# A change to a kernel

A Trainium2 kernel in raw Bass. Each change is traced through the code before it is run; then its result is given, and at the end why.

## The inputs

From the reference program:

~~~python
kernel_name = 'mk_adaln_d2_jaxref_r8_193ed4'
~~~

The reference program's inputs, by name, type and shape:

~~~text
L0_attn_x: float32 [4, 1024, 128]
L0_attn_Wk: float32 [128, 128]
L0_attn_bk: float32 [128]
L0_attn_Wv: float32 [128, 512]
L0_attn_bv: float32 [512]
L0_attn_Wf: float32 [512, 128]
L0_attn_bf: float32 [128]
L0_ffn_router_w: float32 [8, 128]
L0_ffn_router_bias: float32 [8]
L0_ffn_sw1: float32 [128, 256]
L0_ffn_sw3: float32 [128, 256]
L0_ffn_sw2: float32 [256, 128]
L0_ffn_ew1: float32 [8, 128, 128]
L0_ffn_ew2: float32 [8, 128, 128]
L0_c: float32 [4, 128]
L0_wmod: float32 [128, 768]
L1_attn_qkv_w: float32 [384, 128]
L1_attn_proj_w: float32 [128, 128]
L1_attn_proj_b: float32 [128]
L1_attn_curvature: float32 [1, 4, 1, 1]
L1_ffn_router_w: float32 [16, 128]
L1_ffn_bias: float32 [16]
L1_ffn_gate_w: float32 [16, 128, 128]
L1_ffn_up_w: float32 [16, 128, 128]
L1_ffn_down_w: float32 [16, 128, 128]
L1_ffn_sh_gate_w: float32 [128, 256]
L1_ffn_sh_up_w: float32 [128, 256]
L1_ffn_sh_down_w: float32 [256, 128]
L1_c: float32 [4, 128]
L1_wmod: float32 [128, 768]
~~~

## The kernel

This version passes the check below. Parts that the changes do not touch are left out, as marked.

~~~python
from contextlib import ExitStack
import numpy as np
import concourse.bass as bass
from concourse import mybir
P = 128
B, N, D = 4, 1024, 128
NT = N // P
CH = 512
NC = N // CH
HEADS, HD = 16, 8
# ... lines 11 to 16 stand in the diff
K_MAX, K_HYP = PAIRS + 3, PAIRS + 3 + 9
LN_EPS = 1e-5
MASK = -1e38
ARG_GAP = float(np.float32(1.0 + 1e-07) - np.float32(1.0))
# ... lines 21 to 24 left out
HEAD_ORDER = [12, 13, 14, 15, 4, 5, 10, 11, 0, 1, 2, 3, 6, 7, 8, 9]
F32, BF16 = mybir.dt.float32, mybir.dt.bfloat16
ALU, ACT, AX = mybir.AluOpType, mybir.ActivationFunctionType, mybir.AxisListType
STEPS = []
for _c in range(NC):
    for _kb in range(4 * (_c + 1)):
        _q0 = max(_c * CH, _kb * P)
        STEPS.append((_c, _kb, _q0, (_c + 1) * CH - _q0, _kb >= 4 * _c))
NS = len(STEPS)
PIECES = []
for _qb in range(NT):
    for _half in range(_qb // 4 + 1):
        _w = min(CH, (_qb + 1) * P - _half * CH)
        PIECES.append((_qb, _half * CH, _w, 2 * _qb + _half))
# ... lines 39 to 42 left out
def diagonals(g):
    return g // NS * sum(x[4] for x in STEPS) + sum(x[4] for x in STEPS[:g % NS])
def hyp_diagonals(k):
    return sum(STEPS[i // 2][4] for i in range(k))
# ... lines 47 to 52 left out
def piece_groups(l, u, chunks):
    groups = []
    for p, (qb, _, wd, _) in enumerate(PIECES):
        if qb // 4 in chunks:
            heads = max_heads(l, u)
            n = min(CH // wd, len(heads))
            groups += [(u, j, n, p) for j in heads[::n]]
# ... lines 60 to 62 left out
HYP_HALVES = 2 * NS
HYP_POS = [1 + k for k in range(HYP_HALVES)]
NOBODY = -1
def hyp_at(p):
    return HYP_POS.index(p) if p in HYP_POS else NOBODY
# ... lines 68 to 70 left out
STD_UNITS = (UNITS, UNITS - 1)
POSITIONS = (UNITS * NS, max(3 * NS, HYP_POS[-1] + 5) + 1)
# ... lines 73 to 83 left out
JOBS = [score_jobs(l) for l in range(2)]
# ... lines 85 to 89 left out
OUTS = [output_order(l) for l in range(2)]
def side_plan(l, more):
    plan = {p: [] for p in range(-1, POSITIONS[l] + 1)}
    def pieces(u, first, last, chunks=BOTH):
# ... lines 94 to 104 left out
    if l == 0:
# ... lines 106 to 110 left out
        for u in range(1, UNITS):
            first = NS * (u - 1)
# ... lines 113 to 143 left out
SIDE = {(l, more): side_plan(l, more) for l in range(2) for more in (False, True)}
# ... lines 145 to 169 left out
        self.first = [2 * NC + experts * c for c in range(NC)]
        self.last = [2 * NC + experts * (c + 1) - 1 for c in range(NC)]
# ... lines 172 to 175 left out
def adaln_kernel(nc, ins, out):
    with ExitStack() as ctx:
        def sb(name, shape, dt=F32):
            return ctx.enter_context(nc.sbuf_tensor(name, shape, dt))
        def sem(name):
            s = ctx.enter_context(nc.semaphore(name))
            loop_sems.append(s)
            return s
        loop_sems = []
        ps = ctx.enter_context(nc.psum_tensor("ps", [P, 8, CH], F32))
# ... lines 186 to 227 left out
        ones32 = sb("ones32", [P, 32])
# ... lines 229 to 243 left out
        pr = sb("pr", [P, 3, 4, CH])
        wb = sb("wb", [P, 2, 4, CH])
        osb = sb("osb", [P, 2, CH])
        rsb = sb("rsb", [P, 2, CH])
        on = sb("on", [P, UNITS, N])
# ... lines 249 to 255 left out
        wmod = [pr[:].rearrange("p a b c -> p (a b c)")[:, 6 * D * l:6 * D * (l + 1)] for l in range(2)]
# ... lines 257 to 259 left out
        gb = wb[:, 1]
        parts = wb[:].rearrange("p a b c -> p (a b c)").bitcast(BF16)[:, 0:6 * N].rearrange(
# ... lines 262 to 265 left out
        F = [wb[:, 1, 2:4].rearrange("p a n -> p (a n)"), on[:, 2, :]]
        squares = [rsb[:], pr[:, 0, 0:2]]
        cmpa = pr[:, 0].rearrange("p a b -> p (a b)")
# ... lines 269 to 272 left out
        def hyp_x(k):
            c, _, q0, wd, _ = STEPS[k // 2]
            return wb[:, 0, 2 * (k % 2):2 * (k % 2) + 2, q0 - c * CH:q0 - c * CH + wd]
        def hyp_z(b, k):
            c, _, q0, wd, _ = STEPS[k // 2]
# ... lines 278 to 283 stand in the diff
        tp = on[:, 3, CH + 256:CH + 256 + 96].bitcast(BF16).rearrange("p (t s i h) -> p t s i h", t=NT, s=2, i=3)
        tp9 = on[:, 1, 0:288].bitcast(BF16).rearrange("p (t s r) -> p t s r", t=NT, s=2)
        trow = [on[0:36, 3, 0:CH].bitcast(BF16), on[0:36, 2, 0:CH].bitcast(BF16)]
        nbc = on
# ... lines 288 to 290 left out
        gates_dram = nc.dram_tensor("gates_scratch", [2, NC, 16, CH], F32, kind="Internal").ap()
        qparts = nc.dram_tensor("qparts_scratch", [2, HD, 3, HEADS, N], BF16, kind="Internal").ap()
        kparts = nc.dram_tensor("kparts_scratch", [2, 3, HD, HEADS, N], BF16, kind="Internal").ap()
        s_first = ctx.enter_context(nc.semaphore("s_first"))
        s_late = ctx.enter_context(nc.semaphore("s_late"))
# ... lines 296 to 305 left out
        class Attn:
            def __init__(self, l):
                n = f"a{l}_"
# ... lines 309 to 314 left out
                self.ops = [sem(n + f"ops{u}") for u in range(UNITS)]
                self.maxrow = [sem(n + f"maxrow{u}") for u in range(UNITS)]
                self.side = sem(n + "side")
                self.side_out = sem(n + "side_out")
                self.nmp = sem(n + "nmp")
                self.scores = sem(n + "scores")
# ... lines 321 to 326 stand in the diff
                    self.on, self.gelu = sem(n + "on"), sem(n + "gelu")
                self.final = sem(n + "final")
                self.x = sem(n + "x")
        at = [Attn(0), Attn(1)]
        v_ones, tables = sem("v_ones"), sem("tables")
        gb_in = [sem(f"gb_in{r}") for r in range(4)]
        sq_ready, ss_ready, ss_cl = sem("sq_ready"), sem("ss_ready"), sem("ss_cl")
        norm_ready, factors, scaled = sem("norm_ready"), sem("factors"), sem("scaled")
        t_norms, t_col, t_sum, t_inv, t_chain, t_parts, t_ps, t_row, t_krow = (sem("t_" + n) for n in (
# ... lines 336 to 339 left out
        h_prod, h_arg, h_sq, h_root, h_sum, h_log, h_lin, h_score, h_sub, h_exp, h_cut, h_pv = (
            sem("h_" + n) for n in ("prod", "arg", "sq", "root", "sum", "log", "lin", "score", "sub", "exp", "cut",
                                    "pv"))
        y_turn, y_T = sem("y_turn"), sem("y_T")
        class FfnSems:
            def __init__(self, l):
                n = f"f{l}_"
# ... lines 347 to 356 left out
        x_for = [None, at[0].x, fs[0].x, None]
        def chunk(t, c):
            return t[:, c * CH:(c + 1) * CH]
        def tensor_program(pe, b):
            def turn_tiles(src, bank, done, first=None):
                for t in range(NT):
                    if first:
                        first(t)
# ... lines 365 to 367 left out
            def idle(bank, times):
                for _ in range(times):
# ... lines 370 to 380 left out
            def attention(l):
                a = at[l]
                more = b > 0 if l == 0 else b + 1 < B
# ... lines 384 to 392 left out
                if l:
# ... lines 394 to 401 left out
                    def head_sums(i, c):
                        pe.wait_ge(sq_ready, 2 * i + c + 1)
                        if i:
                            pe.wait_ge(a.proj_used, 3 + c)
                        pe.matmul(ps[:, (6 if i else 0) + c, :], w["heads8"][:], squares[i][:, c, :], start=True,
                                  stop=True).then_inc(ss_ready, 1)
# ... lines 408 to 442 left out
                def side_job(kind, g, what):
# ... lines 444 to 450 left out
                    if kind == "piece":
                        u, j0, heads, p = what
                        qb, k0, wd, _ = PIECES[p]
# ... lines 454 to 499 left out
                def take_banks():
# ... lines 501 to 509 left out
                    if n >= 2:
                        hyperbolic, i, pair = JOBS[l][n - 2]
                        if hyperbolic:
                            pe.wait_ge(h_arg, i + 1)
                        else:
                            pe.wait_ge(a.exps, 2 * i + pair + 1)
                    return 2 * (n % 2)
                def scores(g, extra):
                    u, s = divmod(g, NS)
                    c, kb, q0, wd, diag = STEPS[s]
                    k = K_MAX if has_max(l, u) else PAIRS
                    o0 = q0 - c * CH
# ... lines 522 to 526 left out
                    for pair in range(2):
                        bank = take_banks()
                        for j in range(2):
                            o = ps[:, bank + j, o0:o0 + wd]
                            mm = pe.matmul(o, kop[0:k, slot(l, u), 2 * pair + j, kb * P:(kb + 1) * P],
                                           qop[0:k, slot(l, u), 2 * pair + j, q0:q0 + wd], start=True, stop=True)
                            if j == 0 and extra and (pair or l == 0):
# ... lines 534 to 537 left out
                def hyp_scores(k):
                    c, kb, q0, wd, diag = STEPS[k // 2]
                    o0 = q0 - c * CH
# ... lines 541 to 543 left out
                    for j in range(2):
                        mm = pe.matmul(ps[:, bank + j, o0:o0 + wd],
                                       kop[0:K_HYP, slot(l, HYP_UNIT), 2 * (k % 2) + j, kb * P:(kb + 1) * P],
                                       qop[0:K_HYP, slot(l, HYP_UNIT), 2 * (k % 2) + j, q0:q0 + wd],
                                       start=True, stop=True)
                    mm.then_inc(h_prod, 1)
                def out_before(u, c):
                    same = [i for i, (_, v, d) in enumerate(OUTS[l]) if is_hyp(l, v) == is_hyp(l, u)
                            and (v, d) < (u, c)]
                    return max(same, default=-1) + 1
                def values(g, extra):
                    u, s = divmod(g, NS)
                    c, kb, q0, wd, diag = STEPS[s]
                    o0 = q0 - c * CH
                    last = kb == 4 * c + 3
                    if diag:
                        pe.wait_ge(a.cut, diagonals(g + 1))
                    else:
                        pe.wait_ge(a.exps, 2 * (g + 1))
                    if kb == 0:
                        if g == 0:
# ... lines 565 to 585 stand in the diff
                    if diag:
                        pe.wait_ge(h_cut, hyp_diagonals(k + 1))
                    else:
                        pe.wait_ge(h_exp, k + 1)
                    if kb == 0 and c and k % 2 == 0:
                        pe.wait_ge(a.o_out, out_before(HYP_UNIT, c))
                    z = hyp_z(b, k)
                    for i in range(2):
                        j = 2 * (k % 2) + i
                        h = 4 * HYP_UNIT + j
                        mm = pe.matmul(ps[32 * j:32 * j + 32, 5, o0:o0 + wd], vt[:, kb, 32 * h:32 * h + 32],
                                       z[:, i], start=kb == 0, stop=kb == 4 * c + 3, tile_position=(0, 32 * j))
                    mm.then_inc(h_pv, 1)
                def jobs_at(p):
                    return [x for x in SIDE[l, more][p] if x[1] is not None]
# ... lines 601 to 609 left out
                steps = STD_UNITS[l] * NS
                scores(0, [])
                for p in range(POSITIONS[l] + 1):
                    extra = jobs_at(p)
                    if p + 1 < steps:
# ... lines 615 to 620 stand in the diff
                        side_job(*x)
                    if l and hyp_at(p) != NOBODY:
                        hyp_scores(hyp_at(p))
                if l:
                    turns = [count("turn", (i, u, c)) for i, (_, u, c) in enumerate(OUTS[l])]
# ... lines 626 to 630 left out
                            mm.then_inc(y_turn, 1)
                    for c in range(NC):
                        pe.wait_ge(y_T, c + 1)
# ... lines 634 to 639 stand in the diff
                        pe.wait_ge(s_late, late)
                    for c in range(NC):
                        for u in range(UNITS):
                            pe.wait_ge(a.gelu, UNITS * c + u + 1)
                            mm = pe.matmul(ps[:, c, :], w["wf"][:, u, :], on[:, u, c * CH:(c + 1) * CH],
                                           start=u == 0, stop=u == UNITS - 1)
                        mm.then_inc(a.final, 1)
            def ffn(l, b, guest):
# ... lines 648 to 659 left out
                def up(i):
# ... lines 661 to 668 left out
                    elif i >= 2 and f.gated:
# ... lines 670 to 676 left out
                def down(i):
# ... lines 678 to 683 left out
                    pe.matmul(ps[:, c, :], wt, fh[:, i % 3, :], start=i < NC,
                              stop=i == f.last[c]).then_inc(g.down, 1)
# ... lines 686 to 701 left out
            first = Guest(attention(0))
# ... lines 703 to 710 left out
        def scalar_program(act, b):
# ... lines 712 to 726 left out
            def values_out():
                a = at[0]
# ... lines 729 to 732 left out
            def prepare():
                a = at[1]
                def square(i, c):
                    act.wait_ge(norm_ready, 2 * i + c + 1)
                    nc.scalar.activation(squares[i][:, c, :], chunk((on[:, 0, :], kT[:])[i], c),
                                         ACT.Square).then_inc(sq_ready, 1)
                def factor(i, c):
                    n = 2 * i + c
                    r = chunk(F[i], c)
                    act.wait_ge(ss_ready, n + 1)
# ... lines 743 to 755 left out
                nc.scalar.copy(tA, ps[:, 2, 0:64]).then_inc(t_col, 1)
# ... lines 757 to 772 left out
            def attention(l):
                a = at[l]
                more = l == 1 and b + 1 < B
                if l == 0:
                    exp_tables()
                def std0(c):
                    y = sd[:, 0, 4 * c:4 * c + 4]
                    act.wait_ge(ln_var[0], c + 1)
                    link(nc.scalar.activation(y, mv[:, 4 * c:4 * c + 4, 1], ACT.Ln, bias=consts[:, 0:1]))
# ... lines 782 to 788 stand in the diff
                    act.wait_ge(a.s_out, i + 1)
                    nc.scalar.activation(rsb[:, i % 2, :], rsb[:, i % 2, :], ACT.Exp, scale=-1.0).then_inc(a.rs, 1)
                def hyp_max_root(c):
                    z = nr[:, 0, :].rearrange("p (j q) -> p j q", q=NT)[:, :, 4 * c:4 * c + 4]
# ... lines 793 to 822 left out
                def std_exp(g):
                    u, s = divmod(g, NS)
                    c, kb, q0, wd, _ = STEPS[s]
                    o0 = q0 - c * CH
# ... lines 827 to 835 stand in the diff
                    hyp_max_root(0)
                    hyp_max(0)
                for p in range(POSITIONS[l]):
                    if p < steps:
                        std_exp(p)
                    if l:
                        if hyp_at(p - 4) != NOBODY:
                            hyp_exp(hyp_at(p - 4))
                        if hyp_at(p - 3) != NOBODY:
                            hyp_score(hyp_at(p - 3))
                        if hyp_at(p - 2) != NOBODY:
                            hyp_log(hyp_at(p - 2))
                        if hyp_at(p - 1) != NOBODY:
                            hyp_root(hyp_at(p - 1))
                        if ("maxima", None, (HYP_UNIT, (1,))) in SIDE[l, more][p]:
                            hyp_max_root(1)
                        if ("maxima1", None, (HYP_UNIT, (1,))) in SIDE[l, more][p]:
                            hyp_max(1)
                        for c in range(NC):
                            if ("stats0", None, (c,)) in SIDE[l, more][p]:
# ... lines 856 to 864 stand in the diff
                    for c in range(NC):
                        for u in range(UNITS):
                            act.wait_ge(a.on, NC * u + c + 1)
# ... lines 868 to 873 left out
            def ffn(l, guest):
# ... lines 875 to 879 left out
                for i, (kind, e, c) in enumerate(f.work):
# ... lines 881 to 887 left out
                    elif i >= 3:
# ... lines 889 to 895 left out
            first = Guest(values_out()) if b < B else nobody
            if b:
                layer_norm(3, b - 1)
                ffn(1, first)
            first.until(LAST)
# ... lines 901 to 908 left out
        def vector_program(dve, b):
# ... lines 910 to 914 left out
            def rstd(n, c):
# ... lines 916 to 918 left out
                link(nc.vector.scalar_tensor_tensor(out=z, in0=v, scalar=LN_EPS, in1=z, op0=ALU.add,
# ... lines 920 to 943 left out
            def operand_parts(l, first, p, src, r):
                done = at[l].parts
                nc.vector.tensor_copy(p[:, 0, :], src).then_inc(done, 1)
                dve.wait_ge(done, first + 1)
                link(nc.vector.tensor_tensor(r, src, p[:, 0, :], ALU.subtract))
                nc.vector.tensor_copy(p[:, 1, :], r).then_inc(done, 1)
                dve.wait_ge(done, first + 2)
                nc.vector.tensor_tensor(p[:, 2, :], r, p[:, 1, :], ALU.subtract).then_inc(done, 1)
                dve.wait_ge(done, first + 3)
            def prepare():
                a = at[1]
                q0 = on[:, 0, :]
                dsts = (q0, kT[:])
                dve.wait_ge(tables, 32)
                for i in range(2):
                    for c in range(NC):
# ... lines 960 to 964 left out
                        nc.vector.tensor_tensor(chunk(dsts[i], c), chunk(dsts[i], c), chunk(tmp, c),
                                                ALU.add).then_inc(norm_ready, 1)
# ... lines 967 to 976 left out
            def attention(l):
                a = at[l]
                more = b > 0 if l == 0 else b + 1 < B
# ... lines 980 to 1012 left out
                def hyp_maxima_sum(c):
                    z = of_hyp(nr[:, 0, :], c)
                    dve.wait_ge(hyp_s, 2 * c + 1)
                    nc.vector.tensor_tensor(z, z, of_hyp(nr[:, 1, :], c), ALU.add).then_inc(hyp_mx, 1)
# ... lines 1017 to 1022 left out
                def side_job(kind, g, what):
# ... lines 1024 to 1052 left out
                    if kind == "piece":
                        u, j0, heads, p = what
                        qb, k0, wd, col = PIECES[p]
                        ins_ = nc.vector.tensor_reduce(
                            mx[:, nth(l, u) % 2, j0:j0 + heads, qb, col % 2],
                            ps[:, bank, 0:heads * wd].rearrange("p (j n) -> p j n", j=heads), AX.X, ALU.max,
                            negate=True)
                    elif kind == "max":
# ... lines 1061 to 1070 left out
                    elif kind == "out":
# ... lines 1072 to 1075 left out
                    elif kind == "xT":
                        ins_ = nc.vector.tensor_copy(chunk(xT(b + 1), what[0]), ps[:, bank, :])
                    elif kind == "hT":
                        ins_ = nc.vector.tensor_scalar(chunk(hT(b + 1), what[0]), ps[:, bank, :],
                                                       mod[:, 0, 1, b + 1:b + 2], mod[:, 0, 0, b + 1:b + 2],
                                                       ALU.mult, ALU.add)
                    elif kind == "kp":
                        ins_ = nc.vector.tensor_scalar(chunk(kin, what[0]), ps[:, bank, :], cols[:, C_BK:C_BK + 1],
                                                       None, ALU.add)
                    else:
# ... lines 1086 to 1090 left out
                        y = kT[:].rearrange("p (t u j e) -> p t u j e", t=NT, u=UNITS, j=4)
# ... lines 1092 to 1095 left out
                def outputs_out(i):
                    _, u, c = OUTS[l][i]
                    if is_hyp(l, u):
                        dve.wait_ge(h_pv, 2 * (4 + 8 * c))
                    else:
                        dve.wait_ge(a.pv, NS * u + 4 + 8 * c)
                    if i >= 2:
                        if l:
                            dve.wait_ge(a.side, count("turn", (i - 2,) + OUTS[l][i - 2][1:]))
# ... lines 1105 to 1110 stand in the diff
                    bank = 2 * (JOBS[l].index((True, k, k % 2)) % 2)
                    if k >= 2:
                        dve.wait_ge(h_sum, k - 1)
                    dve.wait_ge(h_prod, k + 1)
                    nc.vector.tensor_scalar(hyp_x(k), ps[:, bank:bank + 2, o0:o0 + wd], -1.0, ARG_GAP, ALU.mult,
# ... lines 1116 to 1119 left out
                    nc.vector.scalar_tensor_tensor(out=hyp_z(b, k), in0=hyp_x(k), scalar=2.0, in1=hyp_x(k), op0=ALU.add,
                                                   op1=ALU.mult).then_inc(h_sq, 1)
                def hyp_shift(k):
                    c, kb, q0, wd, _ = STEPS[k // 2]
# ... lines 1124 to 1126 left out
                    nc.vector.tensor_tensor(z, z, nbc[:, j0:j0 + 2, q0:q0 + wd], ALU.add).then_inc(h_sub, 1)
                if l == 0:
# ... lines 1129 to 1132 left out
                    for kind, n, what in SIDE[l, more][-1]:
# ... lines 1134 to 1136 left out
                else:
                    for x in SIDE[l, more][-1]:
                        side_job(*x)
                for p in range(POSITIONS[l] + 1):
                    for i in range(len(OUTS[l])):
                        if OUTS[l][i][0] == p:
                            outputs_out(i)
# ... lines 1144 to 1154 stand in the diff
                for c in range(NC):
                    dve.wait_ge(a.final, c + 1)
                    y, res = ps[:, (2 if l else 0) + c, :], chunk(xT(b), c)
                    if l == 0:
                        if b:
                            dve.wait_ge(x_done, 32)
                        link(nc.vector.scalar_tensor_tensor(out=chunk(tmp, c), in0=y, scalar=cols[:, C_BF:C_BF + 1],
                                                            in1=chunk(hT(b), c), op0=ALU.add, op1=ALU.add))
                        nc.vector.scalar_tensor_tensor(out=res, in0=chunk(tmp, c), scalar=mod[:, l, j, b:b + 1],
                                                       in1=res, op0=ALU.mult, op1=ALU.add).then_inc(a.x, 1)
                    else:
                        link(nc.vector.tensor_scalar(chunk(tmp, c), y, cols[:, C_PB:C_PB + 1], None, ALU.add))
                        nc.vector.scalar_tensor_tensor(out=res, in0=chunk(tmp, c), scalar=mod[:, l, j, b:b + 1],
                                                       in1=res, op0=ALU.mult, op1=ALU.add).then_inc(a.x, 1)
            def top(dst, src, t_, T, E, k):
# ... lines 1170 to 1174 left out
                nc.vector.tensor_reduce(dst, a4, AX.X, ALU.add)
                link(nc.vector.tensor_reduce(t_, a4.rearrange("p t e f -> p t f e"), AX.X, ALU.add))
                link(nc.vector.tensor_tensor(dst, dst, t_, ALU.subtract))
                link(nc.vector.tensor_tensor(dst, dst, w["after"][:, 16 - E:16].unsqueeze(1).broadcast_to([P, T, E]),
                                             ALU.add))
                link(nc.vector.tensor_scalar(dst, dst, k - 0.5, None, ALU.is_lt))
            def route(l, c, stage):
                f, g = FFN[l], fs[l]
                E, T = f.experts, 4
                tiles = slice(T * c, T * c + T)
# ... lines 1185 to 1191 left out
                if stage == 0:
                    dve.wait_ge(g.score, 1)
                    link(nc.vector.tensor_scalar(s, s, 1.0, None, ALU.add))
                    link(nc.vector.reciprocal(s, s))
                    link(nc.vector.tensor_tensor(sb_, s, w[f"rbias{l}"][:].unsqueeze(1).broadcast_to([P, T, E]),
                                                 ALU.add))
                    if l:
# ... lines 1199 to 1205 left out
                        link(nc.vector.tensor_tensor(lg[:, 3, tiles, 0:4], z[:, :, :, 0], z[:, :, :, 1], ALU.add))
                elif stage == 1:
# ... lines 1208 to 1227 left out
                else:
# ... lines 1229 to 1232 left out
                    if l:
                        link(nc.vector.tensor_tensor(t0, t0, wide(rc), ALU.mult))
                        last = nc.vector.tensor_scalar(t0, t0, 2.5, None, ALU.mult)
                    else:
# ... lines 1237 to 1241 left out
                        last = nc.vector.tensor_tensor(t0, t0, m, ALU.add)
                    last.then_inc(g.parts, 1)
            def ffn(l, b, guest):
                f, g = FFN[l], fs[l]
                def update(c):
                    dve.wait_ge(g.down, f.last[c] + 1)
                    nc.vector.scalar_tensor_tensor(out=chunk(xT(b), c), in0=ps[:, c, :], scalar=mod[:, l, 5, b:b + 1],
                                                   in1=chunk(xT(b), c), op0=ALU.mult, op1=ALU.add).then_inc(g.x, 1)
# ... lines 1250 to 1252 left out
                for i, (kind, e, c) in enumerate(f.work):
# ... lines 1254 to 1270 left out
                    if i - f.first[0] < 4:
                        route(l, 1, i - f.first[0])
                    if i == f.last[0] + 2:
# ... lines 1274 to 1278 left out
            first = Guest(attention(0)) if b < B else nobody
            if b:
                layer_norm(3)
                first.until(-2)
                ffn(1, b - 1, first)
            first.until(LAST + 1)
# ... lines 1285 to 1297 left out
        def pool_program(pool, b):
            chain = [0]
            def products(l):
                f, g = FFN[l], fs[l]
                for i, (kind, e, c) in enumerate(f.work):
# ... lines 1303 to 1308 left out
                    elif f.gated:
# ... lines 1310 to 1312 left out
                        pool.wait_ge(g.down, i - 2)
                        nc.gpsimd.tensor_tensor(fh[:, i % 3, :], ft[i % 3], gb[:, n % 4, :],
                                                ALU.mult).then_inc(g.hid, 1)
# ... lines 1316 to 1325 stand in the diff
                    pool.wait_ge(h_exp, k + 1)
                    nc.gpsimd.affine_select(past, past, [[0, 2], [1, P]], ALU.is_ge, 0.0, base=0,
                                            channel_multiplier=-1).then_inc(h_cut, 1)
            def scale_out(u, c):
                i = NC * u + c
                pool.wait_ge(at[0].o_out, i + 1)
                pool.wait_ge(at[0].rs, i + 1)
                nc.gpsimd.tensor_tensor(on[:, u, c * CH:(c + 1) * CH], osb[:, i % 2, :], rsb[:, i % 2, :],
                                        ALU.mult).then_inc(at[0].on, 1)
            def rstd(n):
                for c in range(NC):
                    pool.wait_ge(ln_var[n], c + 1)
                    v = sd[:, 0, 4 * c:4 * c + 4]
                    nc.gpsimd.tensor_scalar(v, mv[:, 4 * c:4 * c + 4, 1], LN_EPS, None, ALU.add).then_inc(ln_eps, 1)
# ... lines 1340 to 1343 left out
            def geometry():
# ... lines 1345 to 1349 left out
                pool.wait_ge(t_col, 1)
                nc.gpsimd.tensor_tensor(tA.rearrange("p (n h) -> p n h", h=4), tA.rearrange("p (n h) -> p n h", h=4),
                                        hyp[:, 0:4].unsqueeze(1).broadcast_to([P, 16, 4]), ALU.add).then_inc(t_sum, 1)
# ... lines 1353 to 1358 left out
                link(nc.gpsimd.tensor_tensor(tT, tT, tU, ALU.add))
# ... lines 1360 to 1375 left out
                rstd(3)
                products(1)
            if b == B:
# ... lines 1379 to 1387 stand in the diff
            nc.gpsimd.memset(vt[:], 1.0).then_inc(v_ones, 1)
            rstd(1)
            products(0)
            rstd(2)
            geometry()
            for p in range(POSITIONS[1]):
                if p < STD_UNITS[1] * NS:
                    cut(1, p)
                if hyp_at(p - 4) != NOBODY:
                    hyp_cut(hyp_at(p - 4))
                k = hyp_at(p - 2)
                if k != NOBODY:
                    pool.wait_ge(h_log, k + 1)
                    for i in range(2):
                        j = 2 * (k % 2) + i
                        z = hyp_z(b, k)[:, i]
                        nc.gpsimd.tensor_scalar(z, z, hyp[:, 4 + j:5 + j], HYP_EPS, ALU.mult, ALU.add).then_inc(h_lin, 1)
                k = hyp_at(p - 1)
                if k != NOBODY:
                    pool.wait_ge(h_root, k + 1)
                    nc.gpsimd.tensor_tensor(hyp_z(b, k), hyp_z(b, k), hyp_x(k), ALU.add).then_inc(h_sum, 1)
        def sync_program(sp, b):
            def load_rows(l, u, side, i):
                heads = slice(4 * u, 4 * u + 4)
                if side:
                    src = kparts[l, :, :, heads, :].rearrange("i d h n -> (i d) (h n)").unsqueeze(1)
                    sp.dma_start(kop[0:PAIRS, slot(l, u), :, :].rearrange("p h n -> p (h n)"),
                                 src.broadcast_to([3 * HD, 3, 4 * N])).then_inc(at[l].ops[u], 16)
                else:
                    src = qparts[l, :, :, heads, :].rearrange("d i h n -> (d i) (h n)")
                    sp.dma_start(qop[24 * i:24 * i + 24, slot(l, u), :, :].rearrange("p h n -> p (h n)"),
                                 src).then_inc(at[l].ops[u], 16)
# ... lines 1420 to 1423 left out
            def store_heads(l, side, i, heads):
                dst = kparts[l, i] if side else qparts[l, :, i]
                return sp.dma_start(dst[:, heads].rearrange("d h n -> h d n"),
                                    parts[HD * heads.start:HD * heads.stop, side, i])
            def store_hyp(side):
                for i in range(3):
                    sp.wait_ge(at[1].parts, 3 * side + i + 1)
                    store_heads(1, side, i, slice(12, 16)).then_inc(hyp_stored[side], 16)
            def load_geometry():
                for op, rows, ready in ((qop, trow[0], t_row), (kop, trow[1], t_krow)):
                    sp.wait_ge(ready, 1)
                    sp.dma_start(op[TROW:TROW + 9, slot(1, HYP_UNIT), :, :], rows).then_inc(at[1].ops[HYP_UNIT], 16)
            def store_parts(l, side, first, p):
                for i in range(3):
                    sp.wait_ge(at[l].parts, first + i + 1)
                    dst = kparts[l, i] if side else qparts[l, :, i]
                    sp.dma_start(dst.rearrange("d h n -> h d n"), p[:, i]).then_inc(at[l].stored[side], 16)
            def gate_rows(l, guest):
                f, g = FFN[l], fs[l]
                guest.until(-2)
                for c in range(NC):
# ... lines 1445 to 1447 left out
                    for e in range(f.experts):
# ... lines 1449 to 1451 left out
                        sp.dma_start(gb[:, n % 4, :], gates_dram[l, c, e:e + 1, :].broadcast_to([P, CH])).then_inc(
                            gb_in[n % 4], 16)
                        guest.until(n)
            def operands0():
# ... lines 1456 to 1459 left out
                sp.wait_ge(at[0].stored[1], 48)
                load_rows(0, 0, 1, 0)
                yield 5
                sp.wait_ge(at[0].stored[0], 48)
# ... lines 1464 to 1470 left out
            def send_maxima(l, more, u, chunks):
                sp.wait_ge(at[l].side_out, side_count(l, more, "max", (u, chunks)))
                for i in range(3):
                    r = MAXROW + i
                    sp.dma_start(qop[r:r + 1, slot(l, u), :, :].rearrange("p j (q n) -> p (j q) n", n=P),
                                 mrow[32 * i:32 * i + 32, :]).then_inc(at[l].maxrow[u], 16)
            def store_out():
                for c in range(NC):
                    sp.wait_ge(at[0].side_out, side_count(0, True, "out", (c,)))
                    sp.dma_start(out[b - 1, c * CH:(c + 1) * CH, :].rearrange("(t p) d -> p t d", p=P),
                                 xn[:, 4 * c:4 * c + 4, :]).then_inc(x_done, 16)
            def spread_hyp_maxima(c):
                sp.wait_ge(at[1].side_out, side_count(1, b + 1 < B, "max", (HYP_UNIT, (c,))))
# ... lines 1484 to 1486 left out
                sp.dma_start(nbc[:, :, c * CH:(c + 1) * CH], rows.broadcast_to([P, 4, CH])).then_inc(hm_in[c], 16)
            nobody = Guest(iter(()))
            if b == B:
                gate_rows(1, nobody)
                for c in range(NC):
                    sp.wait_ge(x_out, c + 1)
                    sp.dma_start(out[b - 1, c * CH:(c + 1) * CH, :].rearrange("(t p) d -> p t d", p=P),
# ... lines 1494 to 1496 left out
            first = Guest(operands0())
            if b:
                gate_rows(1, first)
            first.until(LAST)
# ... lines 1501 to 1507 left out
            sp.wait_ge(at[0].pv, NS)
# ... lines 1509 to 1511 left out
            sp.wait_ge(at[0].x, NC)
            sp.dma_start(cos, ins["cos"]).then_inc(tables, 16)
            sp.dma_start(qop[MAXROW:MAXROW + 3, slot(1, HYP_UNIT), :, :], ins["onerow"]).then_inc(
                at[1].ops[HYP_UNIT], 16)
            sp.dma_start(sin, ins["sin"]).then_inc(tables, 16)
# ... lines 1517 to 1525 left out
            for side in range(2):
                for i in range(3):
                    store_heads(1, side, i, slice(0, 12)).then_inc(at[1].stored[side], 16)
            for u in (0, 1):
                for side in range(2):
                    if u == 0:
                        sp.wait_ge(at[1].stored[side], 48)
# ... lines 1533 to 1537 left out
            sp.wait_ge(at[1].pv, NS)
            load_unit(1, 2)
            send_maxima(1, b + 1 < B, 2, BOTH)
            if b:
                sp.wait_ge(x_done, 32)
        first_sem, last_sem = loop_sems[0].num, loop_sems[-1].num
# ... lines 1544 to 1554 stand in the diff
                sp.dma_start(xin[:], ins["x"][0].rearrange("(t p) d -> p t d", p=P)).then_inc(x_in, 16)
                sp.dma_start(curvb[:], ins["curv"].rearrange("(a e) -> a e", a=1).broadcast_to([P, 4])).then_inc(
                    s_first, 16)
                for dst, src in first_loads:
                    sp.dma_start(dst, src).then_inc(s_first, 16)
                for l, name in ((0, "L0_wmod"), (1, "L1_wmod")):
                    sp.dma_start(wmod[l], ins[name]).then_inc(s_mod, 16)
            @block.gpsimd
            def _(pool):
# ... lines 1564 to 1568 left out
                nc.gpsimd.memset(consts[:, 5:6], -NORM_EPS).then_inc(s_consts, 1)
                nc.gpsimd.memset(nm[:], 0.0)
                nc.gpsimd.memset(ones32[:], 1.0)
                nc.gpsimd.memset(kop[:], 1.0)
            @block.scalar
            def _(act):
# ... lines 1575 to 1577 left out
                nc.scalar.activation(w["c"][:], w["c"][:], ACT.Silu).then_inc(s_silu, 1)
                nc.scalar.preload_act_table_set("natural_log_exp_and_others")
                y = sd[:, 0, :]
                act.wait_ge(s_consts, 1)
# ... lines 1582 to 1590 left out
                for c in range(NC):
                    act.wait_ge(at[1].proj, c + 1)
                    nc.scalar.activation(chunk(kin, c), ps[:, 4 + c, :], ACT.Identity, bias=cols[:, C_BK:C_BK + 1])
            @block.tensor
            def _(pe):
# ... lines 1596 to 1601 left out
                pe.wait_ge(s_silu, 1)
                pe.wait_ge(s_mod, 32)
                for l in range(2):
# ... lines 1605 to 1607 left out
                    mm.then_inc(s_mm, 1)
# ... lines 1609 to 1618 left out
            def _(dve):
# ... lines 1620 to 1624 left out
                def modulation(l):
                    dve.wait_ge(s_mm, l + 1)
# ... lines 1627 to 1670 left out
        for b in range(B + 1):
            with nc.Block() as block:
                @block.sync
                def _(sp):
                    sync_program(sp, b)
                @block.tensor
                def _(pe):
                    tensor_program(pe, b)
                @block.scalar
                def _(act):
                    scalar_program(act, b)
                @block.vector
                def _(dve):
                    vector_program(dve, b)
                @block.gpsimd
                def _(pool):
                    pool_program(pool, b)
            next_batch()
def kernel(**inputs):
# ... lines 1690 to 1702 left out
    heads = np.array(HEAD_ORDER)[pos]
# ... lines 1704 to 1750 left out
~~~

## The check

Each version is built for the chip and then run in the instruction-level simulator with its race detector on. The run must end, and the outputs must be finite and agree with the reference within bounds. A version can fail by a data race, a semaphore race, a deadlock, NaN or inf, wrong values, a read of memory that it has not written, or a refusal by the build. The simulator fills memory that was never written with NaN and refuses most reads of bytes that still belong to an earlier tile.

## Change 1, to the kernel above

~~~diff
--- before.py
+++ after.py
@@ -11,6 +11,7 @@
 UNITS = HEADS // 4
 SLOTS = 3
 HYP_RING = 5
+RING0 = 5
 PAIRS = 3 * HD * 3
 MAXROW = PAIRS
 TROW = PAIRS + 3
@@ -278,6 +279,12 @@
             z = (hT(b).rearrange("p (j n) -> p j n", j=2), tmp.rearrange("p (j n) -> p j n", j=2), rsb[:],
                  wb[:, 1, 0:2], wb[:, 1, 2:4])[k % HYP_RING]
             return z[:, :, q0 - c * CH:q0 - c * CH + wd]
+        def probs(l, g):
+            return pr[:, g % 3] if l or g % RING0 < 3 else wb[:, g % RING0 - 3]
+        def pair_halves(k, heads):
+            _, _, q0, wd, _ = STEPS[(2 * k + 1) % NS]
+            o0 = q0 % CH
+            return [probs(0, 2 * k + i)[:, heads, o0:o0 + wd] for i in range(2)]
         fa, fh = pr[:, 1, 0:3], pr[:, 2, 0:3]
         ft = (on[:, 0, 0:CH], on[:, 0, CH:2 * CH], pr[:, 1, 3])
         tA, tR, tT, tU = (on[:, 3, CH + 64 * i:CH + 64 * (i + 1)] for i in range(4))
@@ -321,6 +328,9 @@
                 self.exps = sem(n + "exps")
                 self.cut = sem(n + "cut")
                 self.pv = sem(n + "pv")
+                if l == 0:
+                    self.added = [sem(n + "added_dve"), sem(n + "added_pool")]
+                    self.sums = sem(n + "sums")
                 self.o_out = sem(n + "o_out")
                 if l == 0:
                     self.s_out, self.rs = sem(n + "s_out"), sem(n + "rs")
@@ -565,21 +575,25 @@
                             pe.wait_ge(a.v, NT if l == 0 else 2)
                         else:
                             pe.wait_ge(a.o_out, out_before(u, c))
-                            if l == 0:
-                                pe.wait_ge(a.s_out, NC * u + c)
                     for j in range(4):
                         h = 4 * u + j
                         mm = pe.matmul(ps[32 * j:32 * j + 32, 4, o0:o0 + wd], vt[:, kb, 32 * h:32 * h + 32],
-                                       pr[:, g % 3, j, o0:o0 + wd], start=kb == 0, stop=last,
+                                       probs(l, g)[:, j, o0:o0 + wd], start=kb == 0, stop=last,
                                        tile_position=(0, 32 * j))
-                        if l and j == 3:
-                            mm.then_inc(a.pv, 1)
-                    if l == 0:
-                        for j in range(4):
-                            mm = pe.matmul(ps[32 * j:32 * j + 32, 5, o0:o0 + wd], ones32[:],
-                                           pr[:, g % 3, j, o0:o0 + wd], start=kb == 0, stop=last,
-                                           tile_position=(0, 32 * j))
-                        mm.then_inc(a.pv, 1)
+                    mm.then_inc(a.pv, 1)
+                def sums(k):
+                    u, s = divmod(2 * k, NS)
+                    c, kb, q0, wd, _ = STEPS[s]
+                    o0 = q0 - c * CH
+                    pe.wait_ge(a.added[0], k + 1)
+                    pe.wait_ge(a.added[1], k + 1)
+                    if kb == 0 and k:
+                        pe.wait_ge(a.s_out, NC * u + c)
+                    for j in range(4):
+                        mm = pe.matmul(ps[32 * j:32 * j + 32, 5, o0:o0 + wd], ones32[:],
+                                       probs(0, 2 * k)[:, j, o0:o0 + wd], start=kb == 0, stop=kb == 4 * c + 2,
+                                       tile_position=(0, 32 * j))
+                    mm.then_inc(a.sums, 1)
                 def hyp_values(k):
                     c, kb, q0, wd, diag = STEPS[k // 2]
                     o0 = q0 - c * CH
@@ -615,6 +629,8 @@
                         scores(p + 1, extra)
                     if p < steps:
                         values(p, extra)
+                    if l == 0 and p % 2 and 3 <= p:
+                        sums((p - 3) // 2)
                     if l and hyp_at(p - 4) != NOBODY:
                         hyp_values(hyp_at(p - 4))
                     for x in extra:
@@ -634,6 +650,7 @@
                         pe.matmul(ps[:, 2 + c, :], w["proj"][:], chunk(hT(b), c), start=True,
                                   stop=True).then_inc(a.final, 1)
                 else:
+                    sums(NS * UNITS // 2 - 1)
                     pe.wait_ge(a.exps, 2 * NS * UNITS)
                     idle(2, 13)
                     if b == 0:
@@ -782,7 +799,7 @@
                     nc.scalar.activation(y, y, ACT.Exp, scale=-0.5).then_inc(ln_std[0], 1)
                 def sums_out(u, c):
                     i = NC * u + c
-                    act.wait_ge(a.pv, NS * u + 4 + 8 * c)
+                    act.wait_ge(a.sums, (NS * u + 4 + 8 * c) // 2)
                     if i >= 2:
                         act.wait_ge(a.on, i - 1)
                     nc.scalar.activation(rsb[:, i % 2, :], ps[:, 5, :], ACT.Ln).then_inc(a.s_out, 1)
@@ -827,9 +844,11 @@
                     for pair in range(2):
                         bank = 2 * (JOBS[l].index((False, g, pair)) % 2)
                         act.wait_ge(a.scores, 2 * g + pair + 1)
-                        if g >= 3:
+                        if l == 0 and g >= RING0:
+                            act.wait_ge(a.sums, (g - RING0) // 2 + 1)
+                        elif l and g >= 3:
                             act.wait_ge(a.pv, g - 2)
-                        nc.scalar.activation(pr[:, g % 3, 2 * pair:2 * pair + 2, o0:o0 + wd],
+                        nc.scalar.activation(probs(l, g)[:, 2 * pair:2 * pair + 2, o0:o0 + wd],
                                              ps[:, bank:bank + 2, o0:o0 + wd], ACT.Exp).then_inc(a.exps, 1)
                 steps = STD_UNITS[l] * NS
                 if l:
@@ -856,9 +875,9 @@
                                 std0(c)
                     else:
                         u, s = divmod(p, NS)
-                        if s == 4:
+                        if s == 6:
                             sums_out(u, 0)
-                        if s == 0 and u:
+                        if s == 2 and u:
                             sums_out(u - 1, 1)
                 if l == 0:
                     sums_out(UNITS - 1, 1)
@@ -1105,6 +1124,14 @@
                         else:
                             dve.wait_ge(a.on, i - 1)
                     nc.vector.tensor_copy(osb[:, i % 2, :], ps[:, 5 if is_hyp(l, u) else 4, :]).then_inc(a.o_out, 1)
+                def add_pair(k):
+                    even, odd = pair_halves(k, slice(0, 2))
+                    if STEPS[(2 * k + 1) % NS][4]:
+                        dve.wait_ge(a.cut, diagonals(2 * k + 2))
+                    else:
+                        dve.wait_ge(a.exps, 2 * (2 * k + 2))
+                    dve.wait_ge(a.pv, 2 * k + 1)
+                    nc.vector.tensor_tensor(even, even, odd, ALU.add).then_inc(a.added[0], 1)
                 def hyp_arg(k):
                     c, kb, q0, wd, _ = STEPS[k // 2]
                     o0 = q0 - c * CH
@@ -1144,11 +1171,14 @@
                     shift = hyp_at(p - 3) if l else NOBODY
                     if l and hyp_at(p - 1) != NOBODY:
                         hyp_arg(hyp_at(p - 1))
-                    first = len(SIDE[l, more][p]) // 2 if shift != NOBODY else 99
+                    adding = l == 0 and p and p % 2 == 0
+                    first = len(SIDE[l, more][p]) // 2 if shift != NOBODY or adding else 99
                     for x in SIDE[l, more][p][:first]:
                         side_job(*x)
                     if shift != NOBODY:
                         hyp_shift(shift)
+                    if adding:
+                        add_pair(p // 2 - 1)
                     for x in SIDE[l, more][p][first:]:
                         side_job(*x)
                 j = 2
@@ -1316,10 +1346,18 @@
             def cut(l, g):
                 c, kb, q0, wd, diag = STEPS[g % NS]
                 if diag:
-                    past = pr[:, g % 3, :, q0 - c * CH:q0 - c * CH + P]
+                    past = probs(l, g)[:, :, q0 - c * CH:q0 - c * CH + P]
                     pool.wait_ge(at[l].exps, 2 * (g + 1))
                     nc.gpsimd.affine_select(past, past, [[0, 4], [1, P]], ALU.is_ge, 0.0, base=0,
                                             channel_multiplier=-1).then_inc(at[l].cut, 1)
+            def add_pair(k):
+                even, odd = pair_halves(k, slice(2, 4))
+                if STEPS[(2 * k + 1) % NS][4]:
+                    pool.wait_ge(at[0].cut, diagonals(2 * k + 2))
+                else:
+                    pool.wait_ge(at[0].exps, 2 * (2 * k + 2))
+                pool.wait_ge(at[0].pv, 2 * k + 1)
+                nc.gpsimd.tensor_tensor(even, even, odd, ALU.add).then_inc(at[0].added[1], 1)
             def hyp_cut(k):
                 if STEPS[k // 2][4]:
                     past = hyp_z(b, k)[:, :, 0:P]
@@ -1379,9 +1417,11 @@
                 return
             for g in range(UNITS * NS):
                 cut(0, g)
-                if g % NS == 4:
+                if g % 2:
+                    add_pair(g // 2)
+                if g % NS == 6:
                     scale_out(g // NS, 0)
-                if g % NS == 0 and g:
+                if g % NS == 2 and g >= NS:
                     scale_out(g // NS - 1, 1)
             scale_out(UNITS - 1, 1)
             pool.wait_ge(at[0].pv, NS * UNITS)
@@ -1544,11 +1584,11 @@
         assert last_sem - first_sem + 1 == len(loop_sems)
         def next_batch():
             nc.all_engine_barrier(sems_to_clear=range(first_sem, last_sem + 1))
-        s_mod = ctx.enter_context(nc.semaphore("s_mod"))
-        s_silu = ctx.enter_context(nc.semaphore("s_silu"))
-        s_mm = ctx.enter_context(nc.semaphore("s_mm"))
+        s_mod = tables
+        s_silu = sq_ready
+        s_mm = ss_ready
         s_ready = ctx.enter_context(nc.semaphore("s_ready"))
-        s_consts = ctx.enter_context(nc.semaphore("s_consts"))
+        s_consts = t_col
         with nc.Block() as block:
             @block.sync
             def _(sp):
~~~

### Trace

1. Hunks, in order.
 - `RING0 = 5`.
 - `probs` maps layer-0 steps to `pr[:, 0..2]` and `wb[:, 0..1]`; `pair_halves` slices two steps of a pair.
 - New semaphores are `added_dve`, `added_pool` and `sums`.
 - PE: `values` loses its ones-matmuls and its `s_out` wait, and `sums(k)` writes bank 5 once per pair.
 - PE loop: `sums` runs at odd p>=3, and once more at the end.
 - ACT: `sums_out` waits on `sums` and moves to s==6 and s==2; `std_exp` waits on `sums`.
 - DVE: `add_pair` on heads 0:2 at even p.
 - Pool: `cut` uses `probs`, `add_pair` on heads 2:4, and `scale_out` moves.
 - Setup: `s_mod`, `s_silu`, `s_mm` and `s_consts` become `tables`, `sq_ready`, `ss_ready` and `t_col`.

2. Shapes. NS is 12: s=0..3 is c=0 (all diagonal), s=4..11 is c=1 (s=8..11 diagonal). Pairs never mix chunks or diagonal kinds. Pair 0 has even wd 512 at 0 and odd q0=128, wd 384, so the add touches columns 128..511 of the even buffer and leaves 0..127 as they are. Pair 5 (s=10,11) has even q0=768 and odd q0=896, so o0=384, wd 128, and `sums` reads o0=256, wd 256. The slice `[P, 2, wd]` is equal on both sides. Each pair is therefore summed exactly.

3. Does the accumulation open and close properly? `start=kb == 0` holds at k=0 and k=2 of a unit, both 512 wide. `stop=kb == 4 * c + 2` falls on s=2 (kb 2) and s=10 (kb 6), the last even steps. The four matmuls go to four different quadrants of bank 5. Per the Trainium skill's PSUM page, `first_mm` clears bits per bank and quadrant, so the heads do not disturb one another, and later narrow widths accumulate where the bit is set.

4. Are all 24 pairs issued? PE: p=3 gives k=0 and p=47 gives k=22, with `sums(NS * UNITS // 2 - 1)` = 23 after the loop. DVE: p=2 gives k=0 and p=48 gives k=23; the loop runs to POSITIONS[0]=48 inclusive. Pool: g=1 gives k=0 and g=47 gives k=23. Counts agree.

5. In-place add against `values`. The even buffer is read by `values(2k)`; both adders hold on `a.pv` >= 2k+1, which is that step's increment on its last matmul. The TensorE page says MATMULs complete in program order, so the last one covers heads 0..3. The odd buffer is only read by the add, alongside `values(2k+1)`. On diagonals the adders wait `diagonals(2k + 2)`, which covers both cuts, and each cut follows its exps. `sums` waits for both `added` semaphores. The adders write disjoint heads, so no race appears.

6. Is a slot refilled too early? `exp(g)` waits `a.sums` >= (g-5)//2+1. For g=5 (slot of step 0): sums(0). For g=6 (slot of step 1): sums(0), after the adders read it, and `sums(0)` sits behind `values(3)` on PE, so `values(1)` is complete. For g=7: 2, sums(1). For g=47 (slot of 42): 22, sums(21). The slot of g-5 always belongs to the pair awaited.

7. Can this ring deadlock? `exp(5)` needs sums(0), at PE p=3 behind `scores(4)` and `values(3)`; these need exps and cuts up to step 3. `exp(7)` needs sums(1), at p=5 behind `scores(6)` and `values(5)`, needing exp up to 5. Generally sums(k) at p=2k+3 lies behind exps at most 2k+3, while its first dependant is exp 2k+5. DVE reaches `add_pair(k)` at p=2k+2 after half that position's side jobs, whose PE halves are issued at PE p=2k+2, before sums(k). No cycle is visible.

8. Bank 5 handover. sums(2) opens c=1 and waits `s_out` >= 1. ACT issues `sums_out(0,0)` at p=6, waiting `sums` >= 2, i.e. sums(1) at PE p=5; sums(2) is at PE p=7. At the unit boundary, sums(6) waits `s_out` >= 2; ACT p=14 waits `sums` >= 6, sums(5) at PE p=13; sums(6) is at p=15. The last `sums_out` waits 24, met by the tail sums(23). PE never writes bank 5 while ACT reads it.

9. `scale_out` order. Pool g=6 waits `rs` 1, needing sums(1), needing Pool's `add_pair(1)` at g=3. Pool g=14 needs `add_pair(5)` at g=11. `o_out` 1 and 2 need `pv` 4 and 12; `values(4)` itself waits for `o_out` 1, so DVE must output before it can add pair 2 (which needs pv 5). The lines of `output_order` are left out. In the DVE loop `outputs_out` precedes `add_pair` at one p. DVE's pair 1 at p=4 needs only pv 3. DVE's `a.on` waits trail: output 2 needs scale 0 (g=6), output 3 needs scale 1 (g=14). Closed as far as printed.

10. Who else owns `wb` while layer 0 runs? `hyp_x` and `hyp_z` use it in layer 1; the batch barrier separates them. `gb` is `wb[:, 1]`, used by `ffn(1, b - 1)`. The first layer-0 write there is `exp(4)`, following scores(4), which PE issues after `values(2)`, which waits cut 3. Pool's cut stands behind `products(1)`, each Q7 core takes its instructions in order, and a completion joins all cores. So the reads of `gb` are over, and a gate DMA still in flight would have had to be consumed.

11. `parts` also lies in `wb`. If layer 0 stages its parts there, those bytes leave by `stored` DMAs, and `load_rows` is held by `sp.wait_ge(at[0].stored[1], 48)` and `[0], 48`; scores follow `ops`, exps follow scores. Full counts mean the data has landed. Other aliases of lines 257 to 272 are left out. After layer 0, `gate_rows(0)`, `fa`, `fh` and the prepare scratch follow `a.x`, hence `a.on`, `rs` and `sums` 24.

12. New operands. Pool and DVE `tensor_tensor` read and write SBUF float32, all starting at partition 0, so neither Pool's PSUM ban nor the quadrant hazard applies. The matmul reads SBUF `wb` at the same width and dtype as `pr`. Every probability byte read was written by exp: `sums` reads just the even step's range.

13. Setup aliases. `s_mod` reaches 32 on `tables`, and the loop later waits `tables` 32 for cos and sin: would that pass early in batch 0? It would unless a clear lies between. Lines 1627 to 1670 are left out. `next_batch` is defined before the setup block, and the setup already waits on the loop semaphore `at[1].proj`, which suggests a clear there, without proving it. Inside setup the counts fit: `s_silu` 1, `s_mm` l+1, `s_consts` 1. The new loop semaphores come from `sem`, so the contiguity assert holds.

14. Weighing. No fault is certain in the printed lines. The possible ones are an unseen missing clear after setup and an unseen `wb` tenant during layer 0. The riskiest new access is `exp(g)` overwriting a slot still being added, and it is closed by `act.wait_ge(a.sums, (g - RING0) // 2 + 1)`. The forecast is a pass.

Verdict before the run: it passes the check (chance of passing: 82 in 100).

### Result

The version failed with a data race.

~~~text
RaceCondition: Single-core race (core 0)
READ(pr) without proper synchronization with prior op WRITE(pr) which is Activation instruction #27, but this READ is only synchronized with Activation instructions through #25.
Prior Instruction I-2984 : ACT Activation wait:S[a0_sums]>=1 out=[dt.float32@pr_set+4096:[[6144, 128], [1, 1024]]] in=[dt.float32@ps_set:[[4096, 128], [1, 1024]], 0, 1, 0] func=ActivationFunctionType.Exp  update:S[a0_exps]++1
Current Instruction I-4105 : DVE TensorTensor wait:S[a0_pv]>=3 out=[dt.float32@pr_set+4480:[[6144, 128], [512, 2], [1, 128]]] in=[dt.float32@pr_set+4480:[[6144, 128], [512, 2], [1, 128]], dt.float32@wb_set+384:[[4096, 128], [512, 2], [1, 128]]] op=AluOpType.add  update:S[a0_added_dve]++1
~~~

## Trying a fix

The prior instruction, ACT, waits `a0_sums` >= 1 and writes two heads at `pr` element 4096, which is `pr[:, 2]`. The current one, DVE, waits `a0_pv` >= 3, so it is `add_pair(1)`: it reads `pr[:, 2]` from column 384 and `wb[:, 0]`, steps 2 and 3. In `probs`, change 1 wrote `pr[:, g % 3] if l or g % RING0 < 3`. The test uses 5, the index 3. Step 5 has 5 % 5 = 0 but 5 % 3 = 2, so `std_exp(5)` overwrites step 2's slot. Its wait, (5 - 5) // 2 + 1 = 1, frees only pair 0. A simple repair is to give step g the slot of step g - 5, as the waits and step 6 of the trace assume. Mending `probs` corrects exp, cut, values, adds and sums together; stronger waits would undo the ring. No other printed place indexes it separately.

~~~diff
--- before.py
+++ after.py
@@ -281,5 +281,6 @@
             return z[:, :, q0 - c * CH:q0 - c * CH + wd]
         def probs(l, g):
-            return pr[:, g % 3] if l or g % RING0 < 3 else wb[:, g % RING0 - 3]
+            r = g % (RING0 if l == 0 else 3)
+            return pr[:, r] if r < 3 else wb[:, r - 3]
         def pair_halves(k, heads):
             _, _, q0, wd, _ = STEPS[(2 * k + 1) % NS]
~~~

Layer 0 now uses three `pr` slots and two `wb` slots in turn, so steps 5 and 6 refill the slots of steps 0 and 1, which `sums(0)` has released. Layer 1 keeps its modulo 3. No count, semaphore or allocation changes. A second fault may still show later: a left-out tenant of `wb`, or the setup aliases such as `s_mod = tables` if no clear follows setup. The printed waits close the ring itself, so a pass is likely. Chance of passing: 88 in 100.

The patched version passed the check.

The run confirms that `probs` was the fault: the patch changes nothing else. It cures it and keeps the five-slot ring; nothing is given up and no order is added. The cause's "stronger waits would undo the ring" is inexact: if `std_exp(5)` waited for `sums(1)`, the build as ordered would deadlock, since `sums(1)` stands behind `values(5)`. The patched version was not run on a chip.

## Why change 1 failed

The rule comes from the code: unless other order already covers it, a refill's wait must reach the last use by the step that last held the buffer. Before the change, `pr[:, g % 3]` and `act.wait_ge(a.pv, g - 2)` agreed on step g - 3. A chip could be harmed too: the Trainium skill's architecture page has engines ordered only by semaphores, so an early exp can replace probabilities still to be added, giving wrong softmax denominators (not run). For step 2's slot this does not depend on timing: `sums(1)` stands behind `values(5)`, which waits for the exps of step 5, so it reads the slot after they have replaced it.

The trace in hindsight. Step 6 failed: "For g=5 (slot of step 0): sums(0)" and "The slot of g-5 always belongs to the pair awaited." It took the slot from the ring's name and checked only the wait. The same step's g=6 entry names the slot of step 1; the code gives slot 0, of step 0. Its closing claim would give g=7 the slot of step 2; the code gives slot 1, of step 1. In both cases the wait happens to suffice. Its g=47 entry names the slot of step 42; the code gives slot 2, last held by step 41, and the wait again happens to suffice. For g=10, by contrast, the code gives slot 1, last held by kernel step 7, while the wait for 3 sums reaches only kernel step 5.

Step 14 picked the right access, a refill of "a slot still being added", and closed it with a wait that does not release that slot. Step 5's "no race appears" looked at `values`, the cuts, `sums` and the other adder only, not at the later exp into the even buffer.

Step 13's suspicion about the setup aliases is no fault found by the check: the patched version keeps those lines.

To carry over. When a change lengthens a buffer ring, evaluate the printed index expression for each step past the first wrap and list which earlier step owns that slot, then compare it with the step that the refill's wait releases.
